# A change to a kernel

A Trainium2 kernel in raw Bass. Each change is traced through the code before it is run; then its result is given, and at the end why.

## The inputs

From the reference program:

~~~python
kernel_name = 'mk_macaron_d1_jaxref_r4_d3e0fe'
_drawn_inputs = setup_inputs
def setup_inputs(seed: int=0):
    np.random.seed(seed)
    _w = jnp.asarray
    def _L0_attn_setup():
        import jax, jax.numpy as jnp
        import numpy as np
        B_SZ, T, D_IN, H = (8, 256, 256, 256)
        key = jax.random.key(seed)
        ks = jax.random.split(key, 9)
        lim_u = 1.0 / np.sqrt(D_IN)
        return {'x': jax.random.normal(ks[0], (B_SZ, T, D_IN), dtype=jnp.float32), 'W_u': jax.random.uniform(ks[1], (H, D_IN), jnp.float32, -lim_u, lim_u), 'b_u': jax.random.uniform(ks[2], (H,), jnp.float32, -lim_u, lim_u), 'W_g': jax.random.uniform(ks[3], (H, D_IN), jnp.float32, -lim_u, lim_u), 'b_g': jax.random.uniform(ks[4], (H,), jnp.float32, -lim_u, lim_u), 'A': jnp.eye(H, dtype=jnp.float32) * 0.6, 'Bm': jax.random.normal(ks[5], (H, H), dtype=jnp.float32), 'Cm': jax.random.normal(ks[6], (H, H), dtype=jnp.float32), 'D': jax.random.normal(ks[7], (H,), dtype=jnp.float32)}
    _L0_attn_in = _L0_attn_setup()
    def _L0_ffn_setup():
        import math
        import jax, jax.numpy as jnp
        from jax import lax
        import numpy as np
        E = 16
        K = 2
        CF = 1.25
        key = jax.random.key(seed)
        k0, k1, k2, k3, k4 = jax.random.split(key, 5)
        B, S, D, H = (2, 512, 256, 256)
        scale = 0.02
        return {'x': jax.random.normal(k0, (B, S, D), dtype=jnp.float32), 'router_w': jax.random.normal(k1, (D, E), dtype=jnp.float32) * scale, 'gate_w': jax.random.normal(k2, (E, D, H), dtype=jnp.float32) * scale, 'up_w': jax.random.normal(k3, (E, D, H), dtype=jnp.float32) * scale, 'down_w': jax.random.normal(k4, (E, H, D), dtype=jnp.float32) * scale}
    _L0_ffn_in = _L0_ffn_setup()
    _d = {'L0_attn_x': _L0_attn_in['x'], 'L0_attn_W_u': _L0_attn_in['W_u'], 'L0_attn_b_u': _L0_attn_in['b_u'], 'L0_attn_W_g': _L0_attn_in['W_g'], 'L0_attn_b_g': _L0_attn_in['b_g'], 'L0_attn_A': _L0_attn_in['A'], 'L0_attn_Bm': _L0_attn_in['Bm'], 'L0_attn_Cm': _L0_attn_in['Cm'], 'L0_attn_D': _L0_attn_in['D'], 'L0_ffn_router_w': _L0_ffn_in['router_w'], 'L0_ffn_gate_w': _L0_ffn_in['gate_w'], 'L0_ffn_up_w': _L0_ffn_in['up_w'], 'L0_ffn_down_w': _L0_ffn_in['down_w']}
    _x0 = _d['L0_attn_x']
    _d['L0_attn_x'] = jax.random.normal(jax.random.fold_in(jax.random.key(seed), 1), (4, 2048, 256), dtype=_x0.dtype)
    del _x0
    return _d
def setup_inputs(seed=0):
    import zlib
    import numpy as np
    out = dict(_drawn_inputs(seed))
    spreads = {}
    factors = {'L0_attn_b_g': 3.414,
     'L0_attn_D': 3.651,
     'L0_ffn_router_w': 8.0,
     'L0_ffn_gate_w': 8.0,
     'L0_ffn_up_w': 8.0,
     'L0_ffn_down_w': 8.0}
    for name, (base, spread) in spreads.items():
        noise = np.random.default_rng([zlib.crc32(name.encode()), seed]).standard_normal(out[name].shape)
        drawn = base * np.exp(spread * noise) if base else spread * noise
        out[name] = jnp.asarray(drawn.astype(out[name].dtype))
    for name, factor in factors.items():
        out[name] = (out[name] * factor).astype(out[name].dtype)
    return out
~~~

## The kernel

This version passes the check below. Parts that the changes do not touch are left out, as marked.

~~~python
from contextlib import ExitStack
import concourse.bass as bass
from concourse import mybir
ALU = mybir.AluOpType
ACT = mybir.ActivationFunctionType
F32 = mybir.dt.float32
F32R = mybir.dt.float32r
BF16 = mybir.dt.bfloat16
U32 = mybir.dt.uint32
X = mybir.AxisListType.X
P = 128
R = 4
STEPS = 16
D = 256
C = D // P
E = 16
K = 2
TOKENS = 4 * 2048
COLS = R * P
BATCHES = 4
CHUNKS = TOKENS // STEPS // BATCHES
CAPACITY = -(-TOKENS * K * 5 // (E * 4))
REGION = TOKENS
BLOCKS = TOKENS * K // P + E
SLOTS = E * REGION + E * P
NOBODY = 1 << 20
UNDERFLOW = -104.0
EPS = 1e-5
PLAN, KEEP = 6, 7
SLOT_E = E // 2
W_COLS = 3 * D
U = 8
G = U // 2
TURNS = BLOCKS // U
SPAN = 2
LEAD = 3
LAG = 7
PAD = LAG - G
LEVELS = CHUNKS.bit_length() - 1
SQUARES = LEVELS + STEPS.bit_length() - 2
def wait(eng, sem, value):
    if not isinstance(value, int) or value > 0:
        eng.wait_ge(sem, value)
def run_steps(eng, tick, total=STEPS, first=2, split=None, done=0):
    for i in range(done, first):
        tick(i, i // 2, i % 2)
    bounds = [first // 2] + ([split // 2] if split else []) + [STEPS // 2]
    for lo, hi in zip(bounds, bounds[1:]):
        with eng.Fori(lo, hi) as t:
            for par in range(2):
                if split:
                    tick(2 * t + par, t, par, hi == split // 2)
                else:
                    tick(2 * t + par, t, par)
    for i in range(STEPS, total):
        tick(i, i // 2, i % 2)
def inside(i, lag):
    return not isinstance(i, int) or 0 <= i - lag < STEPS
def run_blocks(eng, tick, extra, first=1):
    for b in range(U * first):
        tick(b, b // U, b % U)
    with eng.Fori(first, TURNS - 1) as t:
        for u in range(U):
            tick(U * t + u, t, u)
    for u in range(U + extra):
        tick(BLOCKS - U + u, TURNS - 1 + u // U, u % U)
def groups(t, u, ahead=0):
    g = u // G + ahead
    return g % 2, t + g // 2
def is_block(b, lag):
    return not isinstance(b, int) or 0 <= b - lag < BLOCKS
def macaron(nc, x, W_u, b_u, W_g, b_g, A, Bm, Cm, Dv, router_w, gate_w, up_w, down_w, out):
    x_v = x.rearrange("b (q r i) d -> i (b q) r d", r=R, i=STEPS)
    out_v = out.rearrange("b (q r i) d -> i (b q) r d", r=R, i=STEPS)
    def dram(name, shape, dt):
        return nc.dram_tensor(name, shape, dt, kind="Internal").ap()
# ... lines 77 to 82 left out
    split_d = dram("split_d", [SLOT_E, P, 2 * C * W_COLS], F32)
    pow_d = dram("pow_d", [SQUARES, P, C * D], F32)
    xn_v = [t.rearrange("(i p r) d -> i p (r d)", p=P, r=R) for t in xn_d]
    pair_v = [t.rearrange("(i p q) d -> i p (q d)", p=P, q=R * K) for t in pair_d]
    with ExitStack() as ctx:
        def sb(name, shape, dt):
            return ctx.enter_context(nc.sbuf_tensor(name, shape, dt))
        def sem(name):
            return ctx.enter_context(nc.semaphore(name))
        def sems(name, n):
            return [sem(f"{name}{i}") for i in range(n)]
# ... lines 94 to 101 left out
        before = sb("before", [P, P], BF16)
# ... lines 103 to 156 left out
        def part(at, shape):
            n = 1
            for s in shape:
                n *= s
            names = "abcd"[:len(shape)]
            pat = f"p ({' '.join(names)}) -> p {' '.join(names)}"
            return work[:, at:at + n].rearrange(pat, **dict(zip(names, shape)))
        x_in = part(0, [2, R, D])
        pair_in = part(2048, [2, R, K, D])
        xn = part(6144, [2, R, D])
        xnT = part(8192, [C, COLS])
        sig = part(9216, [C, COLS])
# ... lines 169 to 174 left out
        pw = part(5120, [C, D])
        pwT = part(5632, [C, D])
        def ring_part(at):
            return ring[:].rearrange("p s j c w -> p (s j c w)")[:, at:at + 2 * C * COLS].rearrange(
                "p (j c n) -> p j c n", j=2, c=C)
# ... lines 180 to 191 left out
        bank = [ctx.enter_context(nc.psum_tensor(f"bank{i}", [P, 512], F32)) for i in range(8)]
# ... lines 193 to 217 left out
        shift_done = sem("shift_done")
        xn_ready = sem("xn_ready")
        xn_stored = sems("xn_stored", 2)
        xnT_in_psum = sem("xnT_in_psum")
        xnT_ready = sem("xnT_ready")
# ... lines 223 to 237 left out
        square_in_psum = sem("square_in_psum")
        square_ready = sem("square_ready")
        square_stored = sem("square_stored")
        plan_pe = sem("plan_pe")
        plan_dve = sem("plan_dve")
# ... lines 243 to 291 left out
        def phase_end(eng, k):
            eng.drain().then_inc(phase_done, 1)
            eng.wait_ge(phase_done, 5 * k)
        def wait_apart(eng, *waits):
            ready = [(sem, v if isinstance(v, int) else eng.compute_val(v)) for sem, v in waits
                     if not isinstance(v, int) or v > 0]
            eng.wait_ge(phase_done, 5)
            for sem, v in ready:
                eng.wait_ge(sem, v)
        LN_ROUTE, LN_SSM = (0, 2 * STEPS), STEPS
        XL_ROUTE, XL_SSM, XL_SECOND, XL_LAST = (16 * n * STEPS // 2 for n in range(4))
        def layernorm(dve, n, par):
            for r in range(R):
                ins = nc.vector.bn_stats(stats[:, r, :], x_in[:, par, r, :])
            ins.then_inc(stats_done, 1)
            wait_apart(dve, (stats_done, n + 1))
            for r in range(R):
                ins = nc.vector.bn_aggr(mv[:, r, :], stats[:, r, :])
            ins.then_inc(mv_done, 1)
            dve.wait_ge(mv_done, n + 1)
            wait(dve, rstd_done, n)
            nc.vector.tensor_scalar(var[:], mv[:, :, 1], EPS, None, ALU.add).then_inc(var_done, 1)
        def normalize(dve, n, par):
            wait(dve, xnT_in_psum, n - 1)
            dve.wait_ge(rstd_done, n + 1)
            for r in range(R):
                ins = nc.vector.tensor_scalar(xn[:, par, r, :], x_in[:, par, r, :], mv[:, r, 0:1],
                                              rstd[:, r:r + 1], ALU.subtract, ALU.mult)
            ins.then_inc(xn_ready, 1)
        def rstd_step(pool, n):
            pool.wait_ge(var_done, n + 1)
            wait(pool, xn_ready, n)
            nc.gpsimd.tensor_tensor(rstd[:], var[:], minus_half[:], ALU.pow).then_inc(rstd_done, 1)
        def turn_xn(pe, n, par):
            pe.wait_ge(xn_ready, n + 1)
            wait(pe, xnT_ready, n)
            for c in range(C):
                for r in range(R):
                    ins = nc.tensor.transpose(bank[c][:, r * P:(r + 1) * P],
                                              xn[:, par, r, c * P:(c + 1) * P], ident[:])
            ins.then_inc(xnT_in_psum, 1)
        def copy_xnT(act, n, users, used):
            act.wait_ge(xnT_in_psum, n + 1)
            wait(act, users, used)
            for c in range(C):
                ins = nc.scalar.copy(xnT[:, c, :], bank[c][:])
            ins.then_inc(xnT_ready, 1)
        def ends_of(h, c):
            half = BATCHES // 2
            return ends[:, c, :].rearrange("p (b n) -> p b n", b=BATCHES)[:, half * h:half * (h + 1), :]
        def level_part(h, m, width):
            half = BATCHES // 2
            return bank[4 + 2 * h + m][:, 0:half * width].rearrange("p (b n) -> p b n", b=half)
        def flat(ap):
            names = "abcd"[:len(ap.shape) - 1]
            return ap.rearrange(f"p {' '.join(names)} -> p ({' '.join(names)})")
        block = ctx.enter_context(nc.Block())
        @block.sync
        def _(sp):
            def load_x(i, t, par):
                wait(sp, xn_ready, i - 1)
                sp.dma_start(x_in[:, par], x_v[i]).then_inc(x_loaded[par], 16)
            load_x(0, 0, 0)
            for n, w in enumerate((W_u, W_g, Bm, A, Cm)):
                sp.dma_start(raw[:, n], w.rearrange("(c p) d -> p c d", p=P)).then_inc(raw_loaded, 16)
            sp.dma_start(pw[:], A.rearrange("(c p) d -> p c d", p=P)).then_inc(raw_loaded, 16)
            load_x(1, 0, 1)
            sp.dma_start(r_w[:], router_w.rearrange("(c p) e -> p c e", p=P)).then_inc(router_loaded, 16)
            for dst, b in ((bias_u, b_u), (bias_g, b_g)):
                for c in range(C):
                    sp.dma_start(dst[:, c:c + 1],
                                 b.rearrange("(c p a) -> c p a", p=P, a=1)[c]).then_inc(small_loaded, 16)
            sp.dma_start(d_row[:], Dv.rearrange("(a d) -> a d", a=1).broadcast_to([P, D])).then_inc(small_loaded, 16)
            phase_end(sp, 1)
            def load_route(i, t, par):
                if inside(i, 0):
                    if inside(i, 2):
                        load_x(i, t, par)
                        sp.wait_ge(experts_split, 8 * (i - 1))
                    e = t if par else SLOT_E + t
                    for k, w in enumerate((gate_w, up_w, down_w)):
                        sp.dma_start(raw_w[:, par, :, k * D:(k + 1) * D],
                                     w[e].rearrange("(c p) h -> p c h", p=P)).then_inc(raw_w_loaded[par], 16)
                if inside(i, 2) and par == 0:
                    sp.wait_ge(experts_split, 8 * (i - 1))
                    wait(sp, split_saved, 16 * (t - 1))
                    sp.dma_start(split_d[t - 1], flat(split_w[:])).then_inc(split_saved, 16)
            run_steps(sp, load_route, STEPS + 1, first=4)
            sp.wait_ge(split_saved, 16 * SLOT_E)
            phase_end(sp, 2)
            def load_ids(f):
                def load(b, t, u):
                    par, n = groups(t, u)
                    if u % G == 0 and (f or not isinstance(b, int) or b >= U):
                        wait_apart(sp, (ids_loaded[par], 16 * G * (f * TURNS + n)))
                    row = sp.value_load(block_r[0:1, bass.ds(b, 1)], min_val=0, max_val=SLOTS - P)
                    sp.dma_start(slot_ids[:, bass.ds(b, 1)],
                                 slot_d[f][bass.ds(row, P), :]).then_inc(ids_loaded[par], 16)
                run_blocks(sp, load, 0)
            load_ids(0)
            for par in range(2):
                sp.dma_start(x_in[:, par], x_v[par]).then_inc(x_loaded[par], 16)
            phase_end(sp, 3)
            def load_ssm(i, t, par):
                if inside(i, 2):
                    wait(sp, x1_stored[par], 16 * t)
                    sp.dma_start(x_in[:, par], x_v[i]).then_inc(x_loaded[par], 16)
                wait(sp, pair1_added, i - 1)
                sp.dma_start(flat(pair_in[:, par]), pair_v[0][i]).then_inc(pair_loaded[par], 16)
            run_steps(sp, load_ssm)
            sp.wait_ge(pair1_added, STEPS)
            for k in range(LEVELS):
                wait(sp, level_in_psum, 2 * (k - 1))
                sp.dma_start(flat(level_w[:, k % 2]), pow_d[SQUARES - LEVELS + k]).then_inc(level_loaded[k % 2], 16)
            phase_end(sp, 4)
            def second_pass(i, t, par):
                if inside(i, 0):
                    if inside(i, 2):
                        sp.wait_ge(experts_split, 8 * (E + i - 1))
                    for k, w in enumerate((gate_w, up_w, down_w)):
                        sp.dma_start(raw_chunk[:, par, k * D:(k + 1) * D],
                                     w[t, par * P:(par + 1) * P, :]).then_inc(raw_w_loaded[par], 16)
                if inside(i, 2):
                    sp.wait_ge(x2_ready, 2 * (i - 1))
                    sp.dma_start(x2_d[i - 2], flat(x_in[:, par])).then_inc(x2_stored[par], 16)
                if inside(i, 0):
                    wait(sp, ssm_in_psum, 2 * (i - 1))
                    sp.dma_start(flat(e_in[:, par]), e_d[i]).then_inc(e_loaded[par], 16)
                    if inside(i, 2):
                        wait_apart(sp, (x2_stored[par], 16 * t),
                                   (xn_ready, LN_ROUTE[1] + i - 1))
                    sp.dma_start(flat(x_in[:, par]), x1_d[i]).then_inc(x_loaded[par], 16)
            run_steps(sp, second_pass, STEPS + 2)
            for par in range(2):
                sp.wait_ge(x2_stored[par], 8 * STEPS)
            phase_end(sp, 5)
            load_ids(1)
            for par in range(2):
                sp.dma_start(flat(x_in[:, par]), x2_d[par]).then_inc(x_loaded[par], 16)
            phase_end(sp, 6)
            def last_pass(i, t, par):
                if inside(i, 2):
                    sp.wait_ge(out_ready, i - 1)
                    sp.dma_start(out_v[i - 2], x_in[:, par]).then_inc(out_stored[par], 16)
                if inside(i, 0):
                    sp.dma_start(flat(pair_in[:, par]), pair_v[1][i]).then_inc(pair_loaded[par], 16)
                    if inside(i, 2):
                        sp.wait_ge(out_stored[par], 16 * t)
                        sp.dma_start(flat(x_in[:, par]), x2_d[i]).then_inc(x_loaded[par], 16)
            run_steps(sp, last_pass, STEPS + 2)
            for par in range(2):
                sp.wait_ge(out_stored[par], 8 * STEPS)
        @block.gpsimd
        def _(pool):
            nc.gpsimd.memset(empty[:], NOBODY).then_inc(empty_ready, 1)
            nc.gpsimd.memset(ident[:], 0.0)
            nc.gpsimd.memset(ones[:], 1.0)
            nc.gpsimd.memset(upto[:], 1.0)
            nc.gpsimd.memset(ones_e[:], 1.0)
            nc.gpsimd.memset(minus_half[:], -0.5)
            nc.gpsimd.memset(done_upto[:], 0)
            nc.gpsimd.memset(seen[:, 0], 0.0)
            nc.gpsimd.memset(before[:], 1.0)
            nc.gpsimd.memset(reset[:], 1.0).then_inc(const_step, 1)
            pool.wait_ge(const_step, 1)
            nc.gpsimd.affine_select(out=ident[:], in_=ident[:], compare_op=ALU.not_equal, fill=1.0,
                                    base=0, pattern=[[-1, P]], channel_multiplier=1)
            nc.gpsimd.affine_select(out=before[:], in_=before[:], compare_op=ALU.is_gt, fill=0.0,
                                    base=0, pattern=[[1, P]], channel_multiplier=-1)
            nc.gpsimd.affine_select(out=upto[:], in_=upto[:], compare_op=ALU.is_ge, fill=0.0,
                                    base=0, pattern=[[1, E]], channel_multiplier=-1)
            nc.gpsimd.memset(reset[:, :, 0:1], 0.0)
            nc.gpsimd.iota(iota_e[:], pattern=[[1, E]], base=0, channel_multiplier=0)
            nc.gpsimd.iota(region0[:], pattern=[[REGION, E]], base=0, channel_multiplier=0,
                           allow_small_or_imprecise_dtypes=True)
            nc.gpsimd.iota(pair_no[:], pattern=[[COLS * K, STEPS], [1, R * K]], base=0,
                           channel_multiplier=R * K)
            nc.gpsimd.iota(steps128[:], pattern=[[P, REGION // P]], base=0, channel_multiplier=0,
                           allow_small_or_imprecise_dtypes=True)
            nc.gpsimd.iota(block_no[:], pattern=[[1, BLOCKS]], base=0, channel_multiplier=0,
                           allow_small_or_imprecise_dtypes=True)
            nc.gpsimd.iota(block_row[:], pattern=[[P, BLOCKS]], base=0, channel_multiplier=0,
                           allow_small_or_imprecise_dtypes=True)
            phase_end(pool, 1)
            def write_slots(f, i, par):
                wait_apart(pool, (slot_done, STEPS * f + i + 1))
                for q in range(R * K):
                    nc.gpsimd.indirect_dma_start(
                        out=slot_d[f], out_offset=bass.IndirectOffsetOnAxis(ap=slot[:, par, q:q + 1], axis=0),
                        in_=pair_cur[:, par, q:q + 1], in_offset=None).then_inc(slot_written[par], 16)
            def all_written(f):
                for par in range(2):
                    pool.wait_ge(slot_written[par], 16 * R * K * (STEPS // 2) * (f + 1))
# ... lines 485 to 488 left out
            pool.wait_ge(refilled, 16 * SLOT_E)
            run_steps(pool, lambda i, t, par: write_slots(0, i, par))
            all_written(0)
            phase_end(pool, 2)
            def experts(f):
                pool.wait_ge(xg_zero, f + 1)
                def refill(b):
                    lo, hi = (pool.value_load(done_upto[0:1, bass.ds(b - d, 1)], min_val=0, max_val=SLOT_E)
                              for d in (2 * G, G))
                    with pool.If(lo < hi):
                        with pool.Fori(lo, hi) as j:
                            wait_apart(pool, (refilled, 16 * SLOT_E * (f + 1) + 16 * j))
                            pool.dma_start(flat(ring[:, j]), split_d[j]).then_inc(refilled, 16)
                def tick(b, t, u):
                    n = BLOCKS * f + b
                    if u % G == 0 and (not isinstance(b, int) or 8 <= b <= BLOCKS):
                        refill(b)
                    if is_block(b, 0):
# ... lines 507 to 526 left out
            experts(0)
            phase_end(pool, 3)
            def ssm_input(i, t, par):
                last = 1 - par
                if inside(i, 2):
                    pool.wait_ge(gelu_done, i - 1)
                    pool.wait_ge(sig_done, i - 1)
                    nc.gpsimd.tensor_tensor(gelu[:, par], gelu[:, par], sig[:], ALU.mult).then_inc(u_done, 1)
                if inside(i, 0):
                    rstd_step(pool, LN_SSM + i)
                if inside(i, 3):
                    pool.wait_ge(e_ready, i - 2)
                    wait(pool, e_stored[last], 16 * (t - 2 + par))
                    nc.gpsimd.tensor_tensor(flat(e_sb[:, last]), flat(e_split[:, 0]).bitcast(F32),
                                            flat(e_split[:, 1]).bitcast(F32), ALU.add).then_inc(e_summed, 1)
                if inside(i, 0):
                    pool.wait_ge(xn_ready, LN_SSM + i + 1)
                    nc.gpsimd.tensor_tensor(x_in[:, par], x_in[:, par],
                                            d_row[:].unsqueeze(1).broadcast_to([P, R, D]),
                                            ALU.add).then_inc(x1_ready, 1)
                    wait_apart(pool, (x1_ready, i + 1))
                    pool.dma_start(x1_d[i], flat(x_in[:, par])).then_inc(x1_stored[par], 16)
            run_steps(pool, ssm_input, STEPS + 3, first=6)
            for par in range(2):
                pool.wait_ge(x1_stored[par], 8 * STEPS)
            phase_end(pool, 4)
            run_steps(pool, lambda i, t, par: write_slots(1, i, par))
            all_written(1)
            phase_end(pool, 5)
            experts(1)
            phase_end(pool, 6)
        @block.scalar
        def _(act):
            act.wait_ge(small_loaded, 80)
            phase_end(act, 1)
            act.wait_ge(wT_in_psum, 5)
            nc.scalar.copy(flat(wT["a"][:]), bank[3][:])
            nc.scalar.copy(flat(pwT[:]), bank[3][:])
            nc.scalar.copy(flat(wT["c"][:]), bank[4][:]).then_inc(wT_ready, 1)
            for n, name in enumerate("ugba"):
                nc.scalar.copy(flat(wT_split[name][:, 0]), bank[n][:]).then_inc(wT_rounded, 1)
            def exps_of_keys(f):
                act.wait_ge(seen_done, STEPS * (f + 1))
                nc.scalar.activation(exps[:], key[:].rearrange("p i r e -> p (i r) e"), ACT.Exp)
                nc.scalar.activation(exp2[:], key2[:], ACT.Exp).then_inc(keep_act, 1)
            def root(f, i):
                act.wait_ge(var_done, LN_ROUTE[f] + i + 1)
                nc.scalar.activation(std[:], var[:], ACT.Sqrt).then_inc(std_done, 1)
            def normalize_and_store(f, i, t, par):
                n = LN_ROUTE[f] + i
                act.wait_ge(shift_done, STEPS * f + i + 1)
                wait(act, xnT_in_psum, n - 1)
                if inside(i, 2):
                    act.wait_ge(xn_stored[par], 8 * STEPS * f + 16 * t)
                for r in range(R):
                    ins = nc.scalar.activation(xn[:, par, r, :], x_in[:, par, r, :], ACT.Identity,
                                               bias=shift[:, r:r + 1], scale=rstd[:, r:r + 1])
                ins.then_inc(xn_ready, 1)
                act.wait_ge(xn_ready, n + 1)
                act.dma_start(xn_v[f][i], flat(xn[:, par])).then_inc(xn_stored[par], 16)
            def copy_square(i):
                act.wait_ge(square_in_psum, i + 1)
                wait(act, square_stored, 16 * i)
                nc.scalar.copy(flat(pw[:]), bank[4][:])
                nc.scalar.copy(flat(pwT[:]), bank[5][:]).then_inc(square_ready, 1)
                act.wait_ge(square_ready, i + 1)
                act.dma_start(pow_d[i], flat(pwT[:])).then_inc(square_stored, 16)
            def route0(i, t, par, squares=True):
                if inside(i, 0):
                    root(0, i)
                if inside(i, 1):
                    last, tl = 1 - par, t - 1 + par
                    act.wait_ge(raw_w_loaded[last], 16 * 3 * (tl + 1))
                    if par:
                        wait(act, split_saved, 16 * t)
                        rounded_w = flat(split_w[:, 0]).bitcast(F32R)
                    else:
                        rounded_w = flat(ring[:, t - 1, 0])
                    nc.scalar.copy(rounded_w, flat(raw_w[:, last])).then_inc(rounded_in_ring, 1)
                    if squares:
                        copy_square(i - 1)
                if inside(i, 0):
                    normalize_and_store(0, i, t, par)
                    copy_xnT(act, LN_ROUTE[0] + i, logits_done, i)
            def route0_head(i, t, par, squares=True):
                route0(i, t, par, squares and not (isinstance(i, int) and i >= STEPS))
            run_steps(act, route0_head, STEPS + 1, first=4, split=SQUARES)
            copy_square(SQUARES - 1)
            act.wait_ge(square_stored, 16 * SQUARES)
            for par in range(2):
                act.wait_ge(xn_stored[par], 8 * STEPS)
            act.wait_ge(experts_split, 8 * E)
            exps_of_keys(0)
            phase_end(act, 2)
            def experts(f):
                N = BLOCKS * f
                def round_xgT(b, par):
                    act.wait_ge(xgT_in_psum, N + b + 1)
                    wait(act, gu_in_psum, N + b - 1)
                    nc.scalar.copy(xgT[:, par, 0], bank[7 * par][:, 0:D]).then_inc(xgT_rounded, 1)
                def tick(b, t, u):
                    par, last = u % 2, (u + 1) % 2
                    if is_block(b, 0):
                        act.wait_ge(gu_in_psum, N + b + 1)
                        wait(act, hid_done, N + b - 1)
                        nc.scalar.activation(act_g[:, par], bank[2 + par][:, 0:D],
                                             ACT.Silu).then_inc(act_g_done, 1)
                    if is_block(b, 1):
                        act.wait_ge(hidT_in_psum, N + b)
                        wait(act, y_in_psum, N + b - 2)
                        nc.scalar.copy(hidT[:, last, 0], bank[1 + 5 * last][:, 0:D]).then_inc(hidT_rounded, 1)
                    if is_block(b, -2):
                        round_xgT(b + 2, par)
                    if is_block(b, 2):
                        v, tv = (u - 2) % U, t - (u < 2)
                        if v % G == 0:
                            wait(act, y_stored[v // G], 16 * G * (TURNS * f + tv))
                        act.wait_ge(y_in_psum, N + b - 1)
                        nc.scalar.copy(y_sb[:, v], bank[4 + v % 2][:, 0:D]).then_inc(y_ready, 1)
                for b in range(2):
                    round_xgT(b, b)
                run_blocks(act, tick, 2)
            experts(0)
            phase_end(act, 3)
            def ssm_input(i, t, par):
                if inside(i, 1):
                    act.wait_ge(ug_in_psum, i)
                    wait(act, uT_ready, i - 2)
                    for m in range(C):
                        ins = nc.scalar.activation(gelu[:, 1 - par, m, :], bank[2 + m][:], ACT.Gelu,
                                                   bias=bias_u[:, m:m + 1])
                    ins.then_inc(gelu_done, 1)
                if inside(i, 0):
                    act.wait_ge(xnT_in_psum, LN_SSM + i + 1)
                    for c in range(C):
                        ins = nc.scalar.copy(xnT_split[:, 0, c, :], bank[c][:])
                    ins.then_inc(xnT_rounded, 1)
                if inside(i, 1):
                    wait(act, u_done, i - 1)
                    for m in range(C):
                        ins = nc.scalar.activation(sig[:, m, :], bank[4 + m][:], ACT.Sigmoid,
                                                   bias=bias_g[:, m:m + 1])
                    ins.then_inc(sig_done, 1)
                if inside(i, 2):
                    act.wait_ge(e_in_psum, i - 1)
                    wait(act, e_summed, i - 2)
                    for m in range(C):
                        ins = nc.scalar.copy(e_split[:, 0, m, :], bank[6 + m][:])
                    ins.then_inc(e_rounded, 1)
                if inside(i, 1):
                    act.wait_ge(u_done, i)
                    wait(act, e_in_psum, i - 1)
                    nc.scalar.copy(flat(uT_split[:, 0]), flat(gelu[:, 1 - par])).then_inc(uT_rounded, 1)
                if inside(i, 4):
                    act.wait_ge(e_summed, i - 3)
                    act.dma_start(e_d[i - 4], flat(e_sb[:, par])).then_inc(e_stored[par], 16)
            run_steps(act, ssm_input, STEPS + 4, first=4)
            for par in range(2):
                act.wait_ge(e_stored[par], 8 * STEPS)
            phase_end(act, 4)
            def second_pass(i, t, par):
                if inside(i, 2):
                    normalize_and_store(1, i - 2, t - 1, par)
                if inside(i, 0):
                    act.wait_ge(c_in_psum, i + 1)
                    wait(act, s_ready, i - 1)
                    for m in range(C):
                        ins = nc.scalar.copy(c_sb[:, par, m, :], bank[4 + m][:])
                    ins.then_inc(c_ready, 1)
                if inside(i, 2):
                    copy_xnT(act, LN_ROUTE[1] + i - 2, logits_done, STEPS + i - 2)
                if inside(i, 1):
                    root(1, i - 1)
                if inside(i, 0):
                    act.wait_ge(raw_w_loaded[par], 8 * STEPS * 3 + 16 * 3 * (t + 1))
                    nc.scalar.copy(ring[:, t, 0, par, :], raw_chunk[:, par]).then_inc(rounded_in_ring, 1)
            run_steps(act, second_pass, STEPS + 2, first=4)
            for par in range(2):
                act.wait_ge(xn_stored[par], 16 * STEPS)
            act.wait_ge(s_ready, STEPS)
            exps_of_keys(1)
            phase_end(act, 5)
            experts(1)
            phase_end(act, 6)
        @block.tensor
        def _(pe):
            pe.wait_ge(raw_loaded, 96)
            phase_end(pe, 1)
            for n in range(5):
                for k in range(C):
                    for m in range(C):
                        ins = nc.tensor.transpose(bank[n][:, k * D + m * P:k * D + (m + 1) * P],
                                                  raw[:, n, m, k * P:(k + 1) * P], ident[:])
                ins.then_inc(wT_in_psum, 1)
            pe.wait_ge(wT_ready, 5)
            pe.wait_ge(router_loaded, 16)
            def product(out_of, lhs, rhs, m_range=range(C)):
                for m in m_range:
                    for c in range(C):
                        ins = nc.tensor.matmul(out_of(m), lhs(c, m), rhs(c), start=(c == 0), stop=(c == C - 1))
                return ins
            def route_logits(f, i):
                pe.wait_ge(xnT_ready, LN_ROUTE[f] + i + 1)
                wait(pe, key_done, STEPS * f + i)
                for r in range(R):
                    for c in range(C):
                        ins = nc.tensor.matmul(bank[2][:, r * E:(r + 1) * E], xnT[:, c, r * P:(r + 1) * P],
                                               r_w[:, c, :], start=(c == 0), stop=(c == C - 1))
                ins.then_inc(logits_done, 1)
            def route_slots(f, i, par):
                n = STEPS * f + i
# ... lines 738 to 740 left out
                place = bank[3][:, 0:R * E].rearrange("p (r e) -> p r e", r=R)
                nc.tensor.matmul(place, before[:], either[:], start=True, stop=False)
                for r in range(R - 1):
                    nc.tensor.matmul(place[:, r + 1:, :], ones[:],
                                     either[:, r:r + 1, :].broadcast_to([P, R - 1 - r, E]),
                                     start=False, stop=False)
                nc.tensor.matmul(place, ones[:], seen[:, par].unsqueeze(1).broadcast_to([P, R, E]),
                                 start=False, stop=True).then_inc(slots_in_psum, 1)
            def route0(i, t, par, squares=True):
                if inside(i, 0):
                    turn_xn(pe, LN_ROUTE[0] + i, par)
                    if squares:
                        wait(pe, square_ready, i)
                        product(lambda m: bank[4][:, m * D:(m + 1) * D],
                                lambda c, m: pwT[:, c, m * P:(m + 1) * P], lambda c: pw[:, c, :])
                        product(lambda m: bank[5][:, m * D:(m + 1) * D],
                                lambda c, m: pw[:, c, m * P:(m + 1) * P],
                                lambda c: pwT[:, c, :]).then_inc(square_in_psum, 1)
                    route_logits(0, i)
                if inside(i, 1):
                    route_slots(0, i - 1, 1 - par)
            run_steps(pe, route0, STEPS + 1, split=SQUARES)
            def plan(f):
                at = PLAN * f
                pe.wait_ge(seen_done, STEPS * (f + 1))
                if f == 0:
                    pe.wait_ge(square_ready, SQUARES)
                else:
                    pe.wait_ge(c_ready, STEPS)
                pe.wait_ge(xnT_ready, LN_ROUTE[f] + STEPS)
                nc.tensor.matmul(bank[4][0:E, 0:1], seen[:, 0], ones[:, 0:1], start=True,
                                 stop=True).then_inc(plan_pe, 1)
                pe.wait_ge(plan_dve, at + 3)
                nc.tensor.matmul(bank[5][0:E, 0:1], upto[:], blocks_e[:], start=True,
                                 stop=True).then_inc(plan_pe, 1)
                pe.wait_ge(plan_dve, at + 5)
                nc.tensor.matmul(bank[4][0:1, 0:BLOCKS], ones_e[:], past[:], start=True, stop=True)
                nc.tensor.matmul(bank[5][0:1, D:D + BLOCKS], upto[:, SLOT_E - 1:SLOT_E], past[:], start=True, stop=True)
                nc.tensor.matmul(bank[5][0:1, 0:BLOCKS], skip_e[:], past[:], start=True,
                                 stop=True).then_inc(plan_pe, 1)
                pe.wait_ge(keep_dve, KEEP * f + 1)
                nc.tensor.matmul(bank[0][:, 0:K * E], before[:], incl[:, :, R * STEPS - 1], start=True,
                                 stop=True).then_inc(keep_pe, 1)
            def experts(f):
                N = BLOCKS * f
                pe.wait_ge(experts_split, 8 * E * (f + 1))
                def turn_xg(b, t, u):
                    pe.wait_ge(xg_loaded[u], 16 * (TURNS * f + t + 1))
                    wait(pe, xgT_ready, N + b - 1)
                    for c in range(C):
                        ins = nc.tensor.transpose(bank[7 * (u % 2)][:, c * P:(c + 1) * P],
                                                  xg[:, u, c * P:(c + 1) * P], ident[:])
                    ins.then_inc(xgT_in_psum, 1)
                def split_product(out, xT, w):
                    terms = [(c, i, j) for c in range(C) for i, j in ((0, 0), (1, 0), (0, 1))]
                    for n, (c, i, j) in enumerate(terms):
                        ins = nc.tensor.matmul(out, xT[:, i, c * P:(c + 1) * P], w(j, c),
                                               start=(n == 0), stop=(n == len(terms) - 1))
                    return ins
                expert = {}
                def load_experts(b, v, n):
                    _, e = nc.values_load_multi_w_load_instructions(
                        block_e[0:1, bass.ds(LEAD + b, n)], engines=(mybir.EngineType.PE,), min_val=0, max_val=E - 1)
                    for k in range(n):
                        expert[(v + k) % (SPAN * U)] = e[k]
                def tick(b, t, u, v):
                    par, last = u % 2, (u + 1) % 2
                    if is_block(b, 0):
                        if v == 0 and is_block(b, LEAD):
                            load_experts(b - LEAD, v - LEAD, 8)
                        elif v == 0:
                            load_experts(b, v, 5)
                        elif v % 4 == 1 and v > 1:
                            load_experts(b, v, 3 if isinstance(b, int) and b + 3 > BLOCKS - 1 else 4)
                        e = expert[v]
                        pe.wait_ge(refilled, 16 * (SLOT_E * f + 1) + 16 * e)
# ... lines 817 to 850 left out
            def split_terms(m, name, xT):
                return [(wT_split[name][:, j, c, m * P:(m + 1) * P], xT[:, i, c, :])
                        for c in range(C) for i, j in ((0, 0), (1, 0), (0, 1))]
            def sum_of(out, terms):
                for n, (lhs, rhs) in enumerate(terms):
                    ins = nc.tensor.matmul(out, lhs, rhs, start=(n == 0), stop=(n == len(terms) - 1))
                return ins
            def weight_of(name):
                return lambda c, m: wT[name][:, c, m * P:(m + 1) * P]
            def ssm_input(i, t, par):
# ... lines 861 to 870 left out
                if inside(i, 2):
# ... lines 872 to 875 left out
                    ins.then_inc(e_in_psum, 1)
            run_steps(pe, ssm_input, STEPS + 2, first=4)
            for k in range(LEVELS):
                width = CHUNKS - 2 ** k
# ... lines 880 to 890 left out
            def second_pass(i, t, par):
                last = 1 - par
                if inside(i, 0):
                    wait(pe, c_ready, i)
                    product(lambda m: bank[4 + m][:], weight_of("a"),
                            lambda c: c_sb[:, last, c, :]).then_inc(c_in_psum, 1)
                if inside(i, 2):
                    turn_xn(pe, LN_ROUTE[1] + i - 2, par)
                if inside(i, 1):
                    pe.wait_ge(s_ready, i)
                    wait(pe, x2_ready, 2 * (i - 1))
                    for r in range(R):
                        for c in range(C):
                            ins = nc.tensor.matmul(bank[6 + r // 2][:, (r % 2) * D:(r % 2 + 1) * D],
                                                   e_in[:, last, c, r * P:(r + 1) * P], wT["c"][:, c, :],
                                                   start=(c == 0), stop=(c == C - 1))
                        if r % 2 == 1:
                            ins.then_inc(ssm_in_psum, 1)
                if inside(i, 2):
                    route_logits(1, i - 2)
                if inside(i, 3):
                    route_slots(1, i - 3, last)
            run_steps(pe, second_pass, STEPS + 3, first=4)
            plan(1)
            phase_end(pe, 5)
# ... lines 916 to 918 left out
        def _(dve):
            phase_end(dve, 1)
            def rest_of(out, whole, rounded, done):
                nc.vector.tensor_tensor(out, whole, rounded.bitcast(F32), ALU.subtract).then_inc(done, 1)
# ... lines 923 to 925 left out
            def norm_stats(par, tiles):
                for r in tiles:
                    ins = nc.vector.bn_stats(stats[:, r, :], x_in[:, par, r, :])
                return ins
            def norm(f, i, par, tiles=range(R)):
                n = LN_ROUTE[f] + i
                norm_stats(par, tiles).then_inc(stats_done, 1)
                wait_apart(dve, (stats_done, n + 1))
                for r in range(R):
                    ins = nc.vector.bn_aggr(mv[:, r, :], stats[:, r, :])
                ins.then_inc(mv_done, 1)
                dve.wait_ge(mv_done, n + 1)
                nc.vector.tensor_scalar(var[:], mv[:, :, 1], EPS, None, ALU.add).then_inc(var_done, 1)
            def norm_end(f, i):
                n, k = LN_ROUTE[f] + i, STEPS * f + i
                dve.wait_ge(std_done, k + 1)
                nc.vector.reciprocal(guess[:], std[:]).then_inc(guess_done, 1)
# ... lines 943 to 945 left out
                nc.vector.scalar_tensor_tensor(out=square[:], in0=square[:], scalar=-0.5, in1=var[:],
                                               op0=ALU.mult, op1=ALU.mult).then_inc(ratio_done, 1)
                wait(dve, xn_ready, n)
                dve.wait_ge(ratio_done, k + 1)
                nc.vector.scalar_tensor_tensor(out=rstd[:], in0=square[:], scalar=1.5, in1=guess[:],
# ... lines 951 to 1005 left out
            def route0(i, t, par):
                last = 1 - par
                if inside(i, 0):
                    dve.wait_ge(x_loaded[par], XL_ROUTE + 16 * (t + 1))
                    norm(0, i, par)
                if inside(i, 2):
                    choose(0, i - 2, par)
                if inside(i, 0):
                    norm_end(0, i)
                if inside(i, 1):
                    dve.wait_ge(rounded_in_ring, i)
                    w0, w1 = ((split_w[:, k] if par else ring[:, t - 1, k]) for k in range(2))
                    nc.vector.tensor_tensor(flat(w1).bitcast(F32R), flat(raw_w[:, last]), flat(w0).bitcast(F32),
                                            ALU.subtract).then_inc(experts_split, 8)
                if inside(i, 3):
                    place(0, i - 3, t - 2 + par, last)
            run_steps(dve, route0, STEPS + 2, first=4)
            def plan(f):
                at = PLAN * f
                def step(k, ins):
                    ins.then_inc(plan_dve, 1)
                    dve.wait_ge(plan_dve, at + k)
# ... lines 1028 to 1045 left out
                def of(k):
                    return dict(out=weight[:, k].rearrange("p r i -> p i r"),
                                in1=kept[:, k].rearrange("p (r i) -> p i r", r=R),
                                scalar=0.5, op0=ALU.mult, op1=ALU.mult)
# ... lines 1050 to 1071 left out
            def routed(f):
                plan(f)
                for k in range(KEEP - 3):
                    keep(f, k)
                place(f, STEPS - 1, STEPS // 2 - 1, 1)
                for k in range(KEEP - 3, KEEP):
                    keep(f, k)
                nc.vector.memset(xg[:], 0.0).then_inc(xg_zero, 1)
            def experts(f):
                N = BLOCKS * f
                def ids_of(g):
                    return slot_ids[:, bass.ds(G * g, G)]
                def to_gather(g, par, n):
                    dve.wait_ge(ids_loaded[par], 16 * G * (TURNS * f + n + 1))
                    nc.vector.tensor_scalar(gather_ids[:, par, :], ids_of(g), 1, None,
                                            ALU.logical_shift_right).then_inc(gather_ids_done, 1)
                def rest_of_xgT(b, par):
                    dve.wait_ge(xgT_rounded, N + b + 1)
                    nc.vector.tensor_tensor(xgT[:, par, 1], bank[7 * par][:, 0:D], xgT[:, par, 0].bitcast(F32),
                                            ALU.subtract).then_inc(xgT_ready, 1)
                def tick(b, t, u):
# ... lines 1093 to 1103 left out
                    if is_block(b, 0):
                        if u % G == 0:
                            h, n = groups(t, u)
                            wait_apart(dve, (y_stored[h], 16 * G * (TURNS * f + n)))
                            nc.vector.tensor_copy(scatter_ids[:, h, :],
                                                  ids_of(2 * t + u // G)).then_inc(scatter_ids_done, 1)
                        if u % G == 2 and is_block(b, -2 * G + 2):
                            h, n = groups(t, u, 2)
                            dve.wait_ge(xgT_in_psum, N + b + 2)
# ... lines 1113 to 1126 left out
            def add_pairs(i, par, n):
                for r in range(R):
                    ins = nc.vector.scalar_tensor_tensor(
                        out=x_in[:, par, r, :], in0=pair_in[:, par, r, 0, :], scalar=weight[:, 0, r, bass.ds(i, 1)],
                        in1=x_in[:, par, r, :], op0=ALU.mult, op1=ALU.add)
                ins.then_inc(pair0_added, 1)
                dve.wait_ge(pair0_added, n + 1)
                for r in range(R):
                    ins = nc.vector.scalar_tensor_tensor(
                        out=x_in[:, par, r, :], in0=pair_in[:, par, r, 1, :], scalar=weight[:, 1, r, bass.ds(i, 1)],
                        in1=x_in[:, par, r, :], op0=ALU.mult, op1=ALU.add)
                return ins
            def ssm_input(i, t, par):
# ... lines 1140 to 1159 left out
                if inside(i, 2):
                    dve.wait_ge(uT_rounded, i - 1)
                    rest_of(flat(uT_split[:, 1]), flat(gelu[:, par]), flat(uT_split[:, 0]), uT_ready)
            run_steps(dve, ssm_input, STEPS + 3, first=4)
            dve.wait_ge(e_ready, STEPS)
            dve.wait_ge(u_done, STEPS)
# ... lines 1166 to 1179 left out
            for c in range(C):
                nc.vector.tensor_copy(c_sb[:, 1, c, P:].rearrange("p (r q) -> p r q", r=R - 1),
                                      ends[:, c, :].rearrange("p (q r) -> p r q", r=R)[:, 0:R - 1, :])
                first = c_sb[:, 1, c, 0:P].rearrange("p (b q) -> p b q", b=BATCHES)
                nc.vector.tensor_copy(first[:, :, 1:],
                                      ends[:, c, :].rearrange("p (b q r) -> p b q r", b=BATCHES, r=R)[:, :, 0:per - 1, R - 1])
                ins = nc.vector.memset(first[:, :, 0:1], 0.0)
            ins.then_inc(carry_ready, 1)
            phase_end(dve, 4)
            def second_pass(i, t, par):
                last, tl = 1 - par, t - 1 + par
                if inside(i, 4):
                    place(1, i - 4, t - 2, par)
                if inside(i, 3):
                    choose(1, i - 3, last)
                if inside(i, 1):
                    dve.wait_ge(x_loaded[last], XL_SECOND + 16 * (tl + 1))
                    for h in range(2):
                        dve.wait_ge(ssm_in_psum, 2 * (i - 1) + h + 1)
                        x_h = flat(x_in[:, last, 2 * h:2 * h + 2])
                        nc.vector.tensor_tensor(x_h, x_h, bank[6 + h][:], ALU.add).then_inc(x2_ready, 1)
                        wait_apart(dve, (x2_ready, 2 * (i - 1) + h + 1))
                        if h == 0:
                            norm_stats(last, range(0, 2))
                    norm(1, i - 1, last, range(2, R))
                    norm_end(1, i - 1)
                if inside(i, 1):
                    dve.wait_ge(rounded_in_ring, STEPS + i)
                    nc.vector.tensor_tensor(ring[:, tl, 1, last, :], raw_chunk[:, last],
                                            ring[:, tl, 0, last, :].bitcast(F32),
                                            ALU.subtract).then_inc(experts_split, 8)
                if inside(i, 0):
                    dve.wait_ge(e_loaded[par], 16 * (t + 1))
                    dve.wait_ge(c_ready, i + 1)
                    nc.vector.tensor_tensor(flat(e_in[:, par]), flat(e_in[:, par]), flat(c_sb[:, par]),
                                            ALU.add).then_inc(s_ready, 1)
            run_steps(dve, second_pass, STEPS + 3, first=4)
            routed(1)
            phase_end(dve, 5)
            experts(1)
            phase_end(dve, 6)
            def last_pass(i, t, par):
                dve.wait_ge(x_loaded[par], XL_LAST + 16 * (t + 1))
                dve.wait_ge(pair_loaded[par], 8 * STEPS + 16 * (t + 1))
                add_pairs(i, par, STEPS + i).then_inc(out_ready, 1)
            run_steps(dve, last_pass)
_INS = ['L0_attn_x', 'L0_attn_W_u', 'L0_attn_b_u', 'L0_attn_W_g', 'L0_attn_b_g', 'L0_attn_A', 'L0_attn_Bm',
        'L0_attn_Cm', 'L0_attn_D', 'L0_ffn_router_w', 'L0_ffn_gate_w', 'L0_ffn_up_w', 'L0_ffn_down_w']
_OUTS = [((4, 2048, 256), 'float32')]
def kernel(**inputs):
# ... lines 1230 to 1235 left out
    for name in _INS:
        a = _np.ascontiguousarray(inputs[name])
        arrays[f"in_{name}_dram"] = a
        args.append(nc.dram_tensor(f"in_{name}_dram", a.shape, _mybir.dt.from_np(a.dtype), kind="ExternalInput").ap())
    for i, (shape, dtype) in enumerate(_OUTS):
        dt = _mybir.dt.from_np(_np.dtype(dtype))
        args.append(nc.dram_tensor(f"out_{i}_dram", shape, dt, kind="ExternalOutput").ap())
# ... lines 1243 to 1246 left out
~~~

## The check

Each version is built for the chip and then run in the instruction-level simulator with its race detector on. The run must end, and the outputs must be finite and agree with the reference within bounds. A version can fail by a data race, a semaphore race, a deadlock, NaN or inf, wrong values, a read of memory that it has not written, or a refusal by the build. The simulator fills memory that was never written with NaN and refuses most reads of bytes that still belong to an earlier tile.

## Change 1, to the kernel above

~~~diff
--- before.py
+++ after.py
@@ -363,7 +363,9 @@
                                  b.rearrange("(c p a) -> c p a", p=P, a=1)[c]).then_inc(small_loaded, 16)
             sp.dma_start(d_row[:], Dv.rearrange("(a d) -> a d", a=1).broadcast_to([P, D])).then_inc(small_loaded, 16)
             phase_end(sp, 1)
-            def load_route(i, t, par):
+            def store_xn(f, i, par):
+                sp.dma_start(xn_v[f][i], flat(xn[:, par])).then_inc(xn_stored[par], 16)
+            def load_route(i, t, par, squares=True):
                 if inside(i, 0):
                     if inside(i, 2):
                         load_x(i, t, par)
@@ -372,11 +374,18 @@
                     for k, w in enumerate((gate_w, up_w, down_w)):
                         sp.dma_start(raw_w[:, par, :, k * D:(k + 1) * D],
                                      w[e].rearrange("(c p) h -> p c h", p=P)).then_inc(raw_w_loaded[par], 16)
+                if inside(i, 2):
+                    if not inside(i, 0):
+                        sp.wait_ge(xn_ready, i - 1)
+                    store_xn(0, i - 2, par)
+                if inside(i, 2) and squares and not (isinstance(i, int) and i >= SQUARES + 2):
+                    sp.wait_ge(square_ready, i - 1)
+                    sp.dma_start(pow_d[i - 2], flat(pwT[:])).then_inc(square_stored, 16)
                 if inside(i, 2) and par == 0:
                     sp.wait_ge(experts_split, 8 * (i - 1))
                     wait(sp, split_saved, 16 * (t - 1))
                     sp.dma_start(split_d[t - 1], flat(split_w[:])).then_inc(split_saved, 16)
-            run_steps(sp, load_route, STEPS + 1, first=4)
+            run_steps(sp, load_route, STEPS + 2, first=4, split=SQUARES + 2)
             sp.wait_ge(split_saved, 16 * SLOT_E)
             phase_end(sp, 2)
             def load_ids(f):
@@ -421,6 +430,10 @@
                         wait_apart(sp, (x2_stored[par], 16 * t),
                                    (xn_ready, LN_ROUTE[1] + i - 1))
                     sp.dma_start(flat(x_in[:, par]), x1_d[i]).then_inc(x_loaded[par], 16)
+                if inside(i, 2):
+                    if not inside(i, 0):
+                        sp.wait_ge(xn_ready, LN_ROUTE[1] + i - 1)
+                    store_xn(1, i - 2, par)
             run_steps(sp, second_pass, STEPS + 2)
             for par in range(2):
                 sp.wait_ge(x2_stored[par], 8 * STEPS)
@@ -572,7 +585,7 @@
             def root(f, i):
                 act.wait_ge(var_done, LN_ROUTE[f] + i + 1)
                 nc.scalar.activation(std[:], var[:], ACT.Sqrt).then_inc(std_done, 1)
-            def normalize_and_store(f, i, t, par):
+            def normalize_tiles(f, i, t, par):
                 n = LN_ROUTE[f] + i
                 act.wait_ge(shift_done, STEPS * f + i + 1)
                 wait(act, xnT_in_psum, n - 1)
@@ -582,15 +595,11 @@
                     ins = nc.scalar.activation(xn[:, par, r, :], x_in[:, par, r, :], ACT.Identity,
                                                bias=shift[:, r:r + 1], scale=rstd[:, r:r + 1])
                 ins.then_inc(xn_ready, 1)
-                act.wait_ge(xn_ready, n + 1)
-                act.dma_start(xn_v[f][i], flat(xn[:, par])).then_inc(xn_stored[par], 16)
             def copy_square(i):
                 act.wait_ge(square_in_psum, i + 1)
                 wait(act, square_stored, 16 * i)
                 nc.scalar.copy(flat(pw[:]), bank[4][:])
                 nc.scalar.copy(flat(pwT[:]), bank[5][:]).then_inc(square_ready, 1)
-                act.wait_ge(square_ready, i + 1)
-                act.dma_start(pow_d[i], flat(pwT[:])).then_inc(square_stored, 16)
             def route0(i, t, par, squares=True):
                 if inside(i, 0):
                     root(0, i)
@@ -606,7 +615,7 @@
                     if squares:
                         copy_square(i - 1)
                 if inside(i, 0):
-                    normalize_and_store(0, i, t, par)
+                    normalize_tiles(0, i, t, par)
                     copy_xnT(act, LN_ROUTE[0] + i, logits_done, i)
             def route0_head(i, t, par, squares=True):
                 route0(i, t, par, squares and not (isinstance(i, int) and i >= STEPS))
@@ -686,7 +695,7 @@
             phase_end(act, 4)
             def second_pass(i, t, par):
                 if inside(i, 2):
-                    normalize_and_store(1, i - 2, t - 1, par)
+                    normalize_tiles(1, i - 2, t - 1, par)
                 if inside(i, 0):
                     act.wait_ge(c_in_psum, i + 1)
                     wait(act, s_ready, i - 1)
~~~

### Trace

1. The hunks, in order.
 - Hunk 1 adds `store_xn` on SP (reads `xn`, writes `xn_v[f][i]`, increments `xn_stored[par]`) and gives `load_route` a `squares` argument.
 - Hunk 2 adds to `load_route` the store of `xn` step i-2, and the store of `pwT` to `pow_d[i - 2]` behind `square_ready`, incrementing `square_stored`. The call becomes `STEPS + 2, first=4, split=SQUARES + 2`.
 - Hunk 3 adds `store_xn(1, i - 2, par)` to SP's `second_pass`.
 - Hunk 4 renames `normalize_and_store` to `normalize_tiles`.
 - Hunk 5 removes ACT's two stores, each with the wait in front of it (`xn_ready >= n + 1`, `square_ready >= i + 1`).
 - Hunks 6 and 7 rename the two calls.

2. Constants. `CHUNKS` = 8192 / 16 / 4 = 128. `LEVELS` = 8 - 1 = 7. `SQUARES` = 7 + 5 - 2 = 10. SP's split is therefore 12, and the split on ACT and PE is 10.

3. Trips of SP's `run_steps`. Head ticks are 0 to 3, with `squares` at its default of True. The bounds are [2, 6, 8]: t = 2..5 gives i = 4..11 with `hi == split // 2` true, and t = 6..7 gives i = 12..15 with it false. The tail is 16 and 17, where `i >= SQUARES + 2` is true for an int, so no square is stored. Square stores occur at i = 2..11, that is squares 0..9: ten rows of `pow_d`, matching its first dimension. The xn stores run at i = 2..17, that is steps 0..15.

4. Is each phase-2 store of `xn` behind its producer? For i = 2..15, `load_x` in the same tick does `wait(sp, xn_ready, i - 1)`, and the (i-1)th increment is the last tile of step i-2. For i = 16 and 17 the new `sp.wait_ge(xn_ready, i - 1)` does it, with 15 and 16. The write-after-read side is ACT's kept line `act.wait_ge(xn_stored[par], 8 * STEPS * f + 16 * t)`: for step 4 it needs 32 on parity 0, the stores of steps 0 and 2, issued in SP ticks 2 and 4. No unordered access here.

5. Can two stores sharing a semaphore be in flight together? The store of step 2 needs `xn_ready >= 3`, and step 2's normalize waited for `xn_stored[0] >= 16`, so step 0's store had landed. For squares, `copy_square(i)` waits for `square_stored >= 16 * i` before it writes `pwT`, and SP's next store waits for that copy. One store is in flight per semaphore, so the Trainium skill's DMA page, which warns that two DMAs in flight on one semaphore can fill each other's count, has no case to bite on.

6. Can the new two-way dependency between SP and ACT close a cycle in early ticks? On ACT, `copy_square(i - 1)` runs in tick i when `squares` is true.
 - SP tick 2 waits for `square_ready >= 1`: `copy_square(0)`, ACT tick 1, which has no positive wait on `square_stored`.
 - ACT tick 2 runs `copy_square(1)`, waiting for `square_stored >= 16`: SP tick 2.
 - SP tick 3 waits for `square_ready >= 2`: ACT tick 2.
 - Middle trip: SP tick 8 waits for 7, `copy_square(6)`, ACT tick 7; ACT tick 8 waits for 16 * 7 = 112, whose last store is SP tick 8.
 
 In general SP tick i leans on ACT tick i-1, and ACT tick i on SP tick i. That descends as long as `copy_square(i - 2)` really sits in ACT tick i-1.

7. Does it sit there for every i up to 11? ACT's call is `run_steps(act, route0_head, STEPS + 1, first=4, split=SQUARES)` with bounds [2, 5, 8]. Head ticks 1, 2, 3 run `copy_square(0)`, (1), (2). The loop t = 2..4, i = 4..9, runs `copy_square(3)` to (8). The loop t = 5..7, i = 10..15, passes False, so tick 10 does not run `copy_square(9)`. Tick 16 has it off by `i >= STEPS`. The last one is the line after the loop: `copy_square(SQUARES - 1)`, run once ACT has finished all 17 ticks.

8. Which SP tick asks for it? In tick 11 (t = 5, par = 1, `squares` true), SP issues `load_x(11)`, the weights of step 11 and `store_xn(0, 9, 1)`, then runs `sp.wait_ge(square_ready, 10)`. Before ACT's post-loop line `square_ready` stands at 9. SP stops there until ACT has left its loop.

9. Can ACT leave its loop while SP stands at tick 11? ACT tick 12 begins with `root(0, 12)`: `act.wait_ge(var_done, LN_ROUTE[f] + i + 1)`, a wait for 13. The 13th increment is DVE's `norm(0, 12, 0)`. DVE tick 12 first executes `dve.wait_ge(x_loaded[par], XL_ROUTE + 16 * (t + 1))` with par 0, t 6: 112. Parity 0 had `load_x(0)` in phase 1, then steps 2, 4, 6, 8, 10: six loads, 96. The seventh is `load_x(12)` in SP tick 12, behind the wait for `square_ready >= 10`.
 
 The cycle is: SP tick 11 waits for `copy_square(9)`, which follows ACT tick 12, which waits for DVE `norm` of step 12, which waits for SP tick 12.

10. Could anything else raise `square_ready` or load step 12? The printed increment of `square_ready` is only the `.then_inc` in `copy_square`, and its count is ten in all. PE only reads it. `x_in` step 12 is loaded by `load_x` alone in this phase. The left-out lines of DVE's `choose`, `place` and `norm_end` sit on another engine and cannot take away DVE's wait for `x_loaded`; ACT's and SP's streams here are printed. Before the change the store of square 9 was in ACT's own stream after the loop, so SP never waited for it.

11. Earlier failures? Hunk 5 removes the ACT wait `xn_ready >= n + 1`, which only guarded the DMA moved to SP; PE's `turn_xn` has its own `pe.wait_ge(xn_ready, n + 1)`. The removed `square_ready` wait guarded the moved store likewise; PE keeps `wait(pe, square_ready, i)`. The new DMAs are plain SBUF-to-DRAM copies of fp32, legal from SP's queue. `xn`, `pwT` and `flat` are defined in the outer scope before SP's block runs.

12. The remaining place, `second_pass` on SP: for i = 2..15 the store follows `(xn_ready, LN_ROUTE[1] + i - 1)` in the `wait_apart` just above. For 16 and 17 the explicit wait covers 47 and 48. ACT's `normalize_tiles` for step j = i - 2 waits on parity stores up to j - 2, issued in SP tick i - 2. That part is sound, though the run is not expected to reach it.

13. Weighing. The stores are ordered correctly, and the first ticks progress. The step that cannot progress is SP tick 11, with no schedule to escape it, since every link is program order or a semaphore count. The forecast is a hang in the routing phase, with SP at `square_ready >= 10`, ACT at `var_done >= 13` and DVE short of `x_loaded[0] >= 112`.

Verdict before the run: it deadlocks (chance of passing: 3 in 100).

### Result

The version deadlocked.

~~~text
DeadlockException: Deadlock detected!
simulate(): machine quiescent with 42 timeline(s) still parked — deadlock:
  core 0 I-11152: parked on SemWait { wait: SyncWait { sync_type: semaphore, id: 115, ant_name: Some("x_loaded0"), wait_mode: sem_ge_reg, wait_value: None, wait_reg: Some("DVE_tmp_11149") }, receive_overhead_ns: 7 }
  core 0 I-13232: parked on SemWait { wait: SyncWait { sync_type: semaphore, id: 152, ant_name: Some("square_ready"), wait_mode: sem_ge_reg, wait_value: None, wait_reg: Some("SP_tmp_99") }, receive_overhead_ns: 0 }
  core 0 I-1357: parked on SemWait { wait: SyncWait { sync_type: semaphore, id: 148, ant_name: Some("slot_done"), wait_mode: sem_ge_reg, wait_value: None, wait_reg: Some("Pool_tmp_1352") }, receive_overhead_ns: 8 }
  core 0 I-2918: parked on SemWait { wait: SyncWait { sync_type: semaphore, id: 123, ant_name: Some("var_done"), wait_mode: sem_ge_reg, wait_value: None, wait_reg: Some("Activation_tmp_2915") }, receive_overhead_ns: 8 }
  core 0 I-4142: parked on SemWait { wait: SyncWait { sync_type: semaphore, id: 137, ant_name: Some("key_done"), wait_mode: sem_ge_reg, wait_value: None, wait_reg: Some("PE_tmp_4096") }, receive_overhead_ns: 29 }
[cut]
~~~

## Trying a fix

Steps 7 to 9 found it: the message parks SP on `square_ready`, ACT on `var_done` and DVE on `x_loaded0`, likely for 10, 13 and 112. SP must store square 9 outside its ticks; `split=SQUARES` leaves squares 8 and 9 for afterwards.

~~~diff
--- before.py
+++ after.py
@@ -366,4 +366,7 @@
             def store_xn(f, i, par):
                 sp.dma_start(xn_v[f][i], flat(xn[:, par])).then_inc(xn_stored[par], 16)
+            def store_square(i):
+                sp.wait_ge(square_ready, i + 1)
+                sp.dma_start(pow_d[i], flat(pwT[:])).then_inc(square_stored, 16)
             def load_route(i, t, par, squares=True):
                 if inside(i, 0):
@@ -379,12 +382,13 @@
                         sp.wait_ge(xn_ready, i - 1)
                     store_xn(0, i - 2, par)
-                if inside(i, 2) and squares and not (isinstance(i, int) and i >= SQUARES + 2):
-                    sp.wait_ge(square_ready, i - 1)
-                    sp.dma_start(pow_d[i - 2], flat(pwT[:])).then_inc(square_stored, 16)
+                if inside(i, 2) and squares and not (isinstance(i, int) and i >= SQUARES):
+                    store_square(i - 2)
                 if inside(i, 2) and par == 0:
                     sp.wait_ge(experts_split, 8 * (i - 1))
                     wait(sp, split_saved, 16 * (t - 1))
                     sp.dma_start(split_d[t - 1], flat(split_w[:])).then_inc(split_saved, 16)
-            run_steps(sp, load_route, STEPS + 2, first=4, split=SQUARES + 2)
+            run_steps(sp, load_route, STEPS + 2, first=4, split=SQUARES)
+            for i in range(SQUARES - 2, SQUARES):
+                store_square(i)
             sp.wait_ge(split_saved, 16 * SLOT_E)
             phase_end(sp, 2)
~~~

Ticks 2 to 9 store squares 0 to 7, enough for `copy_square(8)` in ACT tick 9. SP tick 11 no longer waits for the last copy. After tick 17 SP stores square 8, which releases ACT's post-loop `copy_square(9)`, then stores square 9: ten stores, one in flight at a time. The remaining risk is an ordering fault in a later phase or a left-out line that the hang concealed; the printed waits around the moved `xn` stores look complete. Chance of passing: 88 in 100.

The patched version passed the check.

The run confirms that the hang is gone and that the check finds no fault that was hidden behind it; the patched version was not run on a chip. The patch cures the fault and keeps both moved stores on SP. It gives up square 8's place in the loop: `copy_square(SQUARES - 1)` now waits until SP's ticks are over. "SP must store square 9 outside its ticks" is too strong: tick 17, which loads nothing, would do too.

## Why change 1 failed

The rule comes from the code: each engine runs its stream in order, so a wait must not need an increment that its own later lines make possible. Before the change both the copy and the store of square 9 stood in ACT's stream after its loop, so no SP load waited behind them. A chip would hang too (not run); the Trainium skill's page on debugging hangs names an unsatisfiable set of semaphore waits as a cause.

The trace in hindsight. The forecast was right, and steps 7 to 9 decided it; they hold. The parked waits bear out the cycle of step 9, and the pass of the patched version shows that the left-out DVE lines mentioned in step 10 add no hang of their own. PE parked on `key_done` and Pool on `slot_done` look like followers, likely because DVE stopped before `choose` and `place` of that tick. The verdict rested on no left-out line. The trace named no second fault. The `xn` stores that it closed in steps 4 and 12 are unchanged in the patched version, which passed.

To carry over. When a store moves to another engine's loop, find for each trip where its producer runs, above all a producer peeled out after its own loop, and check that the producer's engine can reach that point without anything that the waiting engine does only after the wait.
